# A change to a kernel

A Trainium2 kernel in raw Bass. Each change is traced through the code before it is run; then its result is given, and at the end why.

## The inputs

From the reference program:

~~~python
kernel_name = 'mk_recurrent_d1_jaxref_r4_dee1c3'
_drawn_inputs = setup_inputs
def setup_inputs(seed: int=0):
    np.random.seed(seed)
    _w = jnp.asarray
    def _L0_attn_setup():
        import jax, jax.numpy as jnp
        import numpy as np
        B, S, H = (4, 512, 512)
        key = jax.random.key(seed)
        k1, k2, k3 = jax.random.split(key, 3)
        xav_qkv = float(np.sqrt(6.0 / (H + 3 * H)))
        xav_out = float(np.sqrt(6.0 / (H + H)))
        return {'hidden_states': jax.random.normal(k1, (B, S, H), dtype=jnp.float32), 'w_qkv': jax.random.uniform(k2, (3 * H, H), minval=-xav_qkv, maxval=xav_qkv, dtype=jnp.float32), 'b_qkv': jnp.zeros((3 * H,), dtype=jnp.float32), 'w_out': jax.random.uniform(k3, (H, H), minval=-xav_out, maxval=xav_out, dtype=jnp.float32), 'b_out': jnp.zeros((H,), dtype=jnp.float32)}
    _L0_attn_in = _L0_attn_setup()
    def _L0_ffn_setup():
        import jax, jax.numpy as jnp
        import numpy as np
        TOP_K = 2
        EPS = 1e-06
        key = jax.random.key(seed)
        ks = jax.random.split(key, 5)
        B, S, D, E = (4, 512, 512, 8)
        sd = 1.0 / np.sqrt(D)
        return {'x': jax.random.normal(ks[0], (B, S, D), jnp.float32), 'router_w': jax.random.normal(ks[1], (D, E), jnp.float32) * sd, 'router_b': jnp.zeros((E,), jnp.float32), 'expert_w': jax.random.normal(ks[2], (E, D, D), jnp.float32) * sd, 'expert_b': jnp.zeros((E, D), jnp.float32), 'proj_w': jax.random.normal(ks[3], (D, D), jnp.float32) * sd, 'proj_b': jnp.zeros((D,), jnp.float32), 'norm_w': jnp.ones((D,), jnp.float32)}
    _L0_ffn_in = _L0_ffn_setup()
    _d = {'L0_attn_hidden_states': _L0_attn_in['hidden_states'], 'L0_attn_w_qkv': _L0_attn_in['w_qkv'], 'L0_attn_b_qkv': _L0_attn_in['b_qkv'], 'L0_attn_w_out': _L0_attn_in['w_out'], 'L0_attn_b_out': _L0_attn_in['b_out'], 'L0_ffn_router_w': _L0_ffn_in['router_w'], 'L0_ffn_router_b': _L0_ffn_in['router_b'], 'L0_ffn_expert_w': _L0_ffn_in['expert_w'], 'L0_ffn_expert_b': _L0_ffn_in['expert_b'], 'L0_ffn_proj_w': _L0_ffn_in['proj_w'], 'L0_ffn_proj_b': _L0_ffn_in['proj_b'], 'L0_ffn_norm_w': _L0_ffn_in['norm_w']}
    _x0 = _d['L0_attn_hidden_states']
    _d['L0_attn_hidden_states'] = jax.random.normal(jax.random.fold_in(jax.random.key(seed), 1), (2, 1024, 512), dtype=_x0.dtype)
    del _x0
    return _d
def setup_inputs(seed=0):
    import zlib
    import numpy as np
    out = dict(_drawn_inputs(seed))
    spreads = {'L0_attn_b_qkv': (0.0, 0.1),
     'L0_attn_b_out': (0.0, 0.1),
     'L0_ffn_router_b': (0.0, 0.446),
     'L0_ffn_expert_b': (0.0, 0.8),
     'L0_ffn_proj_b': (0.0, 0.387),
     'L0_ffn_norm_w': (1.0, 0.2)}
    factors = {}
    for name, (base, spread) in spreads.items():
        noise = np.random.default_rng([zlib.crc32(name.encode()), seed]).standard_normal(out[name].shape)
        drawn = base * np.exp(spread * noise) if base else spread * noise
        out[name] = jnp.asarray(drawn.astype(out[name].dtype))
    for name, factor in factors.items():
        out[name] = (out[name] * factor).astype(out[name].dtype)
    return out
~~~

## The kernel

This version passes the check below. Parts that the changes do not touch are left out, as marked.

~~~python
from contextlib import ExitStack
import concourse.bass as bass
from concourse import mybir
P = 128
F32 = mybir.dt.float32
F32R = mybir.dt.float32r
I32 = mybir.dt.int32
ALU = mybir.AluOpType
ACT = mybir.ActivationFunctionType
AX = mybir.AxisListType
ds = bass.ds
LN_EPS = 1e-5
RMS_EPS = 1e-6
RSQRT_SEED = float(0x5F3759DF)
class Chain:
    def __init__(self, eng, sem):
        self.eng, self.sem, self.base, self.k, self.total = eng, sem, 0, 0, 0
# ... lines 18 to 21 left out
    def enter(self, turn, steps):
        self.total = self.base + self.k
        self.base, self.k, self.steps = self.total + turn * steps, 0, steps
    def leave(self, turns):
        assert self.k == self.steps, (self.k, self.steps)
        self.base, self.k = self.total + turns * self.steps, 0
def gated_attention_moe(nc, x, w_qkv, b_qkv, w_out_t, b_out, router_w, router_b,
                        expert_w, expert_b, proj_w, proj_b, norm_w, out):
    B, S, D = x.shape
    E = router_w.shape[1]
    T = B * S
    KC = D // P
    G = T // P
    GB = S // P
    QB = 4
    NB = GB // QB
    NP = E + 2
    SLOT_TILES = 2 * T // P + E
    R, RY = 4, 8
    SPLITS = (0, 1, 2, E - 1, 3, 4, 5, 6, E)
    EARLY = 4
    SCALE = float(D) ** -0.5
    assert D == KC * P == 512 and GB % QB == 0 and SLOT_TILES % 2 == 0
    x_v = x.rearrange("b (t p) h -> b p t h", p=P)
    x_g = x.rearrange("b (t p) h -> (b t) p h", p=P)
    out_g = out.rearrange("b (t p) h -> (b t) p h", p=P)
    wqkv_v = w_qkv.rearrange("(w c p) h -> w p c h", w=3, p=P)
    wout_v = w_out_t.rearrange("(c p) n -> p c n", p=P)
# ... lines 50 to 52 left out
    s_d = nc.dram_tensor("s_scratch", (T, D), F32).ap()
# ... lines 54 to 56 left out
    s_g = s_d.rearrange("(g p) h -> g p h", p=P)
    y_g = y_d.rearrange("(g p) h -> g p h", p=P)
    with ExitStack() as ctx:
        def sb(name, shape, dt=F32, stack=ctx):
            return stack.enter_context(nc.sbuf_tensor(name, shape, dt))
        def sem(name):
            return ctx.enter_context(nc.semaphore(name))
        def sems(name, n):
            return [sem(f"{name}{i}") for i in range(n)]
        ident = sb("ident", [P, P])
        ones = sb("ones", [P, P])
# ... lines 68 to 73 left out
        bcols = sb("bcols", [P, 3, KC])
        tb = sb("tb", [P, KC])
        stats = sb("stats", [P, GB, 6])
# ... lines 77 to 80 left out
        rw = sb("rw", [P, KC, NP])
        rw_hl = sb("rw_hl", [P, KC, 2, NP], F32R)
        rb_bc = sb("rb_bc", [P, NP])
        sbias = sb("sbias", [P, D])
# ... lines 85 to 97 left out
        xb = sb("xb", [P, GB, D])
        wraw = xb[:, :, :].rearrange("p (a c) n -> p a c n", a=2)
        xn = sb("xn", [P, 2, D])
        with ExitStack() as a:
# ... lines 102 to 114 left out
            prob = sb("prob", [P, S], F32, a)
            so = sb("so", [P, 2, D], F32, a)
        with ExitStack() as a:
            raw = [sb(f"raw_{n}", [P, KC, D], F32, a) for n in ("q", "k", "v", "o")]
        with ExitStack() as a:
            sb("raw_qk", [P, 2, KC, D], F32, a)
            xb1 = sb("xb1", [P, GB, D], F32, a)
        xbs = (xb, xb1)
        assert B == 2 and GB == 2 * KC
        with ExitStack() as a:
            W = sb("W", [P, E, 2, KC, D], F32R, a)
            bias_e = sb("bias_e", [P, E, D], F32, a)
# ... lines 127 to 130 left out
        with ExitStack() as a:
            xf = sb("xf", [P, G - R, D], F32, a)
            sf = sb("sf", [P, G - R, D], F32, a)
            yy = sb("yy", [P, G, D], F32, a)
            y1 = sb("y1", [P, RY, D], F32, a)
            y2 = sb("y2", [P, RY, D], F32, a)
            comb = sb("comb", [P, R, D], F32, a)
# ... lines 138 to 143 left out
        x_at = lambda g: xb[:, g, :] if g < R else xf[:, g - R, :]
        s_at = lambda g: xb[:, R + g, :] if g < R else sf[:, g - R, :]
        rows = (xn[:, 0, :], xn[:, 1, :], xg[:, 0, :], xg[:, 1, :])
# ... lines 147 to 152 stand in the diff
            starts = sb("starts", [P, 2, 2 * E], F32, a)
            slots = sb("slots", [P, SLOT_TILES, E], F32, a)
# ... lines 155 to 162 stand in the diff
        fold = sem("fold")
        fold_h = sem("fold_h")
# ... lines 165 to 170 stand in the diff
        xn_st = sems("xn_st", 2)
        t_done = sem("t_done")
# ... lines 173 to 182 left out
        ab_read = sem("ab_read")
        s_done = sem("s_done")
# ... lines 185 to 189 left out
        so_st = sems("so_st", 2)
# ... lines 191 to 197 left out
        we_in = sems("we_in", 2)
        wr_in = sems("wr_in", 2)
# ... lines 200 to 203 left out
        be_in = sem("be_in")
        ix_in = sem("ix_in")
        xg_in = sems("xg_in", 4)
# ... lines 207 to 210 left out
        y_st = sems("y_st", 2)
        fin_x = sems("fin_x", G // R)
        fin_s = sems("fin_s", G // R)
# ... lines 214 to 216 left out
        y_in = sems("y_in", RY)
        y1_done = sem("y1_done")
        c_done = sem("c_done")
# ... lines 220 to 223 left out
        sq_d = sem("sq_d")
        z_done = sem("z_done")
# ... lines 226 to 238 stand in the diff
            return (we_in[k % 2], 16 * (k // 2 + 1)) if k < BY_POOL else (wr_in[k % 2], 16 * ((k - BY_POOL) // 2 + 1))
        def load_raw(eng, k):
            e = SPLITS[k]
            eng.dma_start(wraw[:, k % 2, :, :], expert_v[e] if e < E else proj_v).then_inc(raw_in(k)[0], 16)
        def halves(m):
            k, c = EARLY + m // 2, slice(m % 2 * KC // 2, (m % 2 + 1) * KC // 2)
# ... lines 245 to 247 left out
        def rsqrt(eng, link, r, v, t):
            link(eng.tensor_scalar(r.bitcast(I32), v.bitcast(I32), -0.5, RSQRT_SEED, ALU.mult, ALU.add))
            for _ in range(3):
                link(eng.tensor_tensor(t, r, r, ALU.mult))
                link(eng.tensor_tensor(t, t, v, ALU.mult))
                link(eng.tensor_scalar(t, t, -0.5, 1.5, ALU.mult, ALU.add))
                link(eng.tensor_tensor(r, r, t, ALU.mult))
        @block.sync
# ... lines 256 to 269 stand in the diff
            for b in range(B):
                with sp.Fori(0, GB // 2) as i:
                    for h in range(2):
# ... lines 273 to 283 stand in the diff
                    .then_inc(y_st[h], 16)
            for i in range(PEEL):
# ... lines 286 to 298 stand in the diff
                .then_inc(vec2_in, 16)
            for n in range(1, G // R):
                w, at = slice(R * n, R * n + R), slice(R * n - R, R * n)
                if n > 1:
                    sp.wait_ge(c_done, R * (n - 1))
                sp.dma_start(xf[:, at, :], x_all[:, w, :]).then_inc(fin_x[n], 16)
# ... lines 305 to 311 stand in the diff
                sp.wait_ge(xn_st[q], 8 * G)
                sp.wait_ge(y_st[q], 8 * SLOT_TILES)
        @block.gpsimd
        def _(pool):
            link = Chain(pool, pl)
            pool.memset(ones[:, :], 1.0).then_inc(const, 1)
            link(pool.memset(ident[:, :], 0.0))
            pool.affine_select(out=ident[:, :], in_=ident[:, :], compare_op=ALU.not_equal, fill=1.0,
                               base=0, pattern=[[-1, P]], channel_multiplier=1).then_inc(const, 1)
            pool.wait_ge(const, 1)
            pool.affine_select(out=tri[:, :], in_=ones[:, :], compare_op=ALU.is_gt, fill=0.0,
                               base=0, pattern=[[1, P]], channel_multiplier=-1).then_inc(const, 1)
            pool.iota(rank8[:, :, :], [[0, G], [-1, E]], base=E, channel_multiplier=0,
                      allow_small_or_imprecise_dtypes=True).then_inc(const, 1)
            pool.iota(thr[:, :, :], [[0, E], [P, G]], base=0, channel_multiplier=0,
                      allow_small_or_imprecise_dtypes=True).then_inc(const, 1)
            pool.iota(slot_i[:, :, :], [[1, SLOT_TILES], [0, E]], base=0, channel_multiplier=0,
                      allow_small_or_imprecise_dtypes=True).then_inc(const, 1)
# ... lines 330 to 342 stand in the diff
            pool.wait_ge(routed, 1)
            pool.wait_ge(zero_out, 16)
# ... lines 345 to 348 left out
            def early_low(k):
                e = SPLITS[k]
                pool.wait_ge(e_hi, k + 1)
                pool.tensor_tensor(W[:, e, 1, :, :], wraw[:, k % 2, :, :], W[:, e, 0, :, :], ALU.subtract)\
# ... lines 353 to 362 stand in the diff
                pool.indirect_dma_start(rows[q], None, xn_d,
                                        bass.IndirectOffsetOnAxis(idx[:, q:q + 1], 0)).then_inc(xg_in[q], 16)
            for q in range(2):
                pool.wait_ge(xn_st[q], 8 * G)
# ... lines 367 to 376 stand in the diff
            with pool.Fori(0, SLOT_TILES // 4 - 1) as i:
                link.enter(i, 4)
# ... lines 379 to 381 left out
            link.leave(SLOT_TILES // 4 - 1)
            for q in range(2):
                pool.wait_ge(y_st[q], 8 * SLOT_TILES)
            def gather_y(g, q):
                for n, y in enumerate((y1, y2)):
                    pool.indirect_dma_start(y[:, q, :], None, y_d,
# ... lines 388 to 418 stand in the diff
                nc.scalar.copy(dst, sc[:, (n % 4) // 2, n % 2, :]).then_inc(fold_h, 1)
            for n in range(KC):
                fold_high(n)
            for b in range(B):
                def hi(g, t, h):
                    act.wait_ge(t_done, g + 1)
                    nc.scalar.copy(st_h[:, h, :, :], tp[:, h, :, :]).then_inc(hi_done, 1)
                    act.wait_ge(hi_done, g + 1)
                    nc.scalar.copy(xt_h[:, :, ds(t * P, P)], st_h[:, h, :, :]).then_inc(xh_done, 1)
                def v_hi(g, t, h):
                    act.wait_ge(ab_full, 24 * b + t + 1)
                    nc.scalar.copy(v_h[:, ds(t, 1), :].rearrange("p a n -> p (a n)"), ab[:, h, :]).then_inc(ab_hi, 1)
# ... lines 431 to 433 left out
                with act.Fori(0, GB // 2 - 1) as i:
                    for h in range(2):
                        v_hi(g0 + 2 * i + h, 2 * i + h, h)
# ... lines 437 to 448 stand in the diff
                    act.wait_ge(*raw_in(k))
                    nc.scalar.copy(W[:, e, 0, :, :], wraw[:, k % 2, :, :]).then_inc(e_hi, 1)
                def attention_block(i, route_here=False, tail=False):
                    for c in range(KC):
                        act.wait_ge(ab_full, 24 * b + 8 + 8 * i + c + 1)
                        nc.scalar.activation(t_h[:, c, :], ab[:, c % 2, :], ACT.Identity, bias=tb[:, c:c + 1])\
                            .then_inc(ab_hi, 1)
                    def pt_split(j):
                        act.wait_ge(ptr_done, 1 + g0 + QB * i + j + 1)
                        nc.scalar.copy(pt_h[:, j % 2, :, :], tp[:, :, :, :].rearrange("p a c n -> p (a c) n"))\
                            .then_inc(pt_hi, 1)
                    for j in range(QB):
# ... lines 461 to 464 left out
                        act.wait_ge(mx, g0 + QB * i + j + 1)
                        act.wait_ge(ptr_done, g0 + QB * i + j + 1)
# ... lines 467 to 480 left out
            def g_split(i, h):
                act.wait_ge(g_t, i + 1)
                nc.scalar.copy(st_h[:, h, :, :], tp[:, h, :, :]).then_inc(g_hi, 1)
            def silu(i, h):
                act.wait_ge(ab_read, 2 + 24 * B + i + 1)
                nc.scalar.activation(yt[:, h, :], yt[:, h, :], ACT.Silu).then_inc(silu_d, 1)
            def w_high(m):
                k, whole, high, _ = halves(m)
                act.wait_ge(*raw_in(k))
                nc.scalar.copy(high, whole).then_inc(w_hi, 1)
            def load_next(k):
                act.wait_ge(w_lo, 2 * (k - 1 - EARLY))
                load_raw(act, k)
            act.wait_ge(s_done, G)
# ... lines 495 to 498 left out
            act.wait_ge(ab_full, 24 * B)
# ... lines 500 to 518 left out
            def normalise(g):
                act.wait_ge(fin_x[g // R], 16)
                nc.scalar.activation(yy[:, g, :], x_at(g), ACT.Identity, bias=shift[:, g:g + 1],
                                     scale=rstd[:, g:g + 1]).then_inc(xn_back, 1)
            def c_split(g):
                act.wait_ge(c_t, g + 1)
                nc.scalar.copy(st_h[:, g % 2, :, :], tp[:, g % 2, :, :]).then_inc(c_hi, 1)
            def squares(g):
                act.wait_ge(ab_read, 2 + 24 * B + SLOT_TILES + g + 1)
# ... lines 528 to 534 stand in the diff
            act.wait_ge(vec2_in, 32)
            nc.scalar.copy(pb_h[:, :], pb[:, :]).then_inc(pb_hi, 1)
# ... lines 537 to 541 left out
        def _(dve):
            link = Chain(dve, dv)
# ... lines 544 to 562 stand in the diff
                ve, vo = stats[:, :, 2], stats[:, :, 5]
                m, r = mean[:, g0:g0 + GB], rstd[:, g0:g0 + GB]
# ... lines 565 to 567 left out
                link(vec.tensor_tensor(v, ve, vo, ALU.add))
                link(vec.tensor_scalar(a, a, 0.25, LN_EPS, ALU.mult, ALU.add))
                link(vec.scalar_tensor_tensor(v, v, 1.0 / D, a, ALU.mult, ALU.add))
                link(vec.tensor_tensor(m, me, mo, ALU.add))
# ... lines 572 to 574 left out
            def normalise(b, t, h, first=False):
                g = GB * b + t
                if not first:
                    dve.wait_ge(t_done, g - 1)
                    dve.wait_ge(xn_st[h], 8 * (g - h))
                vec.tensor_scalar(xn[:, h, :], xbs[b][:, ds(t, 1), :].rearrange("p a n -> p (a n)"),
                                  mean[:, ds(g, 1)], rstd[:, ds(g, 1)], ALU.subtract, ALU.mult).then_inc(xn_ready, 1)
            def lo(b, t, h):
# ... lines 583 to 586 left out
                vec.tensor_copy(xt_l[:, :, ds(t * P, P)], st_l[:, h, :, :]).then_inc(xl_done, 1)
            def read_logits(b):
# ... lines 589 to 591 left out
                link(vec.tensor_reduce(L, two.rearrange("p (t a n) -> p t n a", t=GB, a=2), AX.X, ALU.add))
                link(vec.tensor_tensor(L, L, rb_bc[:, :].unsqueeze(1).to_broadcast([P, GB, NP]), ALU.add))
                dve.sem_inc(lg_read, 1)
            def v_lo(b, t, h):
                dve.wait_ge(ab_hi, 16 * b + t + 1)
                vec.tensor_tensor(v_l[:, ds(t, 1), :].rearrange("p a n -> p (a n)"), ab[:, h, :],
                                  v_h[:, ds(t, 1), :].rearrange("p a n -> p (a n)"), ALU.subtract).then_inc(ab_read, 1)
            def fold_low(n):
                dve.wait_ge(fold_h, n + 1)
# ... lines 601 to 615 stand in the diff
                wide = lambda n: route[:, n, :, :]
                per_token = lambda v: v.unsqueeze(2).to_broadcast([P, G, E])
                def best(values, top, last, onehot):
# ... lines 619 to 621 left out
                    link(vec.tensor_reduce(last, wide(0), AX.X, ALU.max))
                    link(vec.tensor_tensor(onehot, rank8[:, :, :], per_token(last), ALU.is_equal))
                best(L, row(0), row(1), wide(1))
                link(vec.scalar_tensor_tensor(wide(2), wide(1), -3e38, L, ALU.mult, ALU.add))
                best(wide(2), row(2), row(1), wide(3))
                vec.tensor_tensor(wide(4), wide(1), wide(3), ALU.add).then_inc(a_done, 1)
# ... lines 628 to 652 left out
                n_tiles, first = small[:, 8, 0:E], small[:, 11, 0:E]
# ... lines 654 to 670 left out
                link(vec.tensor_tensor(wide(7), wide(7), wide(5), ALU.add))
                for onehot, pos in ((wide(1), pos1), (wide(3), pos2)):
                    link(vec.tensor_tensor(wide(8), wide(7), onehot, ALU.mult))
                    link(vec.tensor_reduce(row(1), wide(8), AX.X, ALU.add))
                    link(vec.tensor_copy(pos[:, :], row(1)))
                    at, cell = row(2).bitcast(I32), (cell1 if pos is pos1 else cell2)
                    link(vec.tensor_scalar(at, pos[:, :], P - 1, None, ALU.bitwise_and))
                    link(vec.tensor_scalar(cell[:, :], pos[:, :], P.bit_length() - 1, None, ALU.logical_shift_right))
                    link(vec.scalar_tensor_tensor(cell[:, :], at, float(SLOT_TILES), cell[:, :], ALU.mult, ALU.add))
# ... lines 680 to 685 left out
            batch_stats(0)
            normalise(0, 0, 0, True)
# ... lines 688 to 694 stand in the diff
                with dve.Fori(0, GB // 2 - 1) as i:
                    for h in range(2):
# ... lines 697 to 702 left out
                    v_lo(b, GB - 2 + h, h)
                if b + 1 < B:
# ... lines 705 to 710 stand in the diff
                    normalise(b + 1, 1, 1)
                    fold_low(KC + 3)
                    read_logits(b)
                def attention_block(i, routing=None, tail=False):
# ... lines 715 to 717 left out
                    for c in range(KC):
                        dve.wait_ge(ab_hi, 16 * b + 8 + KC * i + c + 1)
                        vec.scalar_tensor_tensor(t_l[:, c, :], ab[:, c % 2, :], tb[:, c:c + 1], t_h[:, c, :],
                                                 ALU.add, ALU.subtract).then_inc(ab_read, 1)
# ... lines 722 to 724 left out
                    def row_max(j):
                        n = g0 + QB * i + j
                        key = logits[:, ds(n, 1), E:E + 1].rearrange("p a n -> p (a n)")
                        dve.wait_ge(s_done, n + 1)
# ... lines 729 to 732 left out
                    def pt_low(j):
                        dve.wait_ge(pt_hi, g0 + QB * i + j + 1)
                        vec.tensor_tensor(pt_l[:, j % 2, :, :], tp[:, :, :, :].rearrange("p a c n -> p (a c) n"),
                                          pt_h[:, j % 2, :, :], ALU.subtract).then_inc(pt_lo, 1)
                    def attn_out(j):
                        dve.wait_ge(ab_full, 24 * b + 8 + 8 * i + 4 + j + 1)
                        link(vec.reciprocal(small[:, 4 + j, 3:4], small[:, 4 + j, 2:3]))
                        dve.wait_ge(so_st[j % 2], 8 * g0 + 32 * i + 16 * (j // 2) + 16)
                        vec.scalar_tensor_tensor(so[:, j % 2, :], ab[:, j % 2, :], small[:, 4 + j, 3:4], sbias[:, :],
                                                 ALU.mult, ALU.add).then_inc(ab_read, 1)
# ... lines 743 to 776 left out
            def add_bias(i, h, first=False):
                e = dve.value_load(texp[0:1, ds(i, 1)], min_val=0, max_val=E - 1)
                dve.wait_ge(ab_full, 24 * B + i + 1)
                if not first:
                    dve.wait_ge(y_st[h], 8 * (i - h))
                vec.tensor_tensor(yt[:, h, :], ab[:, h, :], bias_e[:, ds(e, 1), :].rearrange("p a n -> p (a n)"),
                                  ALU.add).then_inc(ab_read, 1)
            g_low(0, 0)
            for i in range(PEEL):
                g_low(i + 1, (i + 1) % 2)
                if i == 0:
                    for q in range(2):
                        dve.wait_ge(so_st[q], 16 + 8 * G)
                    dve.wait_ge(be_in, 16)
# ... lines 791 to 800 left out
            def combine(g):
                q = g % RY
                dve.wait_ge(y1_done, g + 1)
                vec.scalar_tensor_tensor(comb[:, g % R, :], y2[:, q, :], w2[:, g:g + 1], y1[:, q, :],
                                         ALU.mult, ALU.add).then_inc(c_done, 1)
# ... lines 806 to 809 left out
            def add_product(g):
                dve.wait_ge(xn_back, g + 1)
                dve.wait_ge(ab_full, 24 * B + SLOT_TILES + g + 1)
                vec.tensor_tensor(yy[:, g, :], ab[:, g % 2, :], yy[:, g, :], ALU.add).then_inc(ab_read, 1)
            def weigh(g):
                dve.wait_ge(sq_d, g + 1)
                vec.tensor_tensor(yy[:, g, :], yy[:, g, :], nrm_bc[:, :], ALU.mult).then_inc(z_done, 1)
            def times_s(g):
# ... lines 818 to 823 stand in the diff
            for step in range(-1, G + LAG):
                for lag, do in ((-1, combine), (0, c_low), (1, add_product), (LAG, times_s), (2, weigh)):
# ... lines 826 to 828 left out
        def _(pe):
# ... lines 830 to 833 left out
            def transpose_tile(src, h):
                for c in range(KC):
# ... lines 836 to 862 stand in the diff
                    pe.wait_ge(xn_ready, g + 1)
                    if not first:
                        pe.wait_ge(lo_done, g - 1)
                    transpose_tile(xn[:, h, :], h).then_inc(t_done, 1)
                def tile_product(g, t, h):
                    pe.wait_ge(lo_done, g + 1)
                    pe.wait_ge(ab_read, 24 * b + t + 1)
                    for c in range(KC):
                        last = product(ab[:, h, :], st_h[:, h, c, :], st_l[:, h, c, :],
                                       nw_h[:, c, :], nw_l[:, c, :], c == 0, c == KC - 1)
# ... lines 873 to 881 stand in the diff
                with pe.Fori(1, GB // 2 - 1) as i:
                    for h in range(2):
                        turn(g0 + 2 * i + h + 1, 1 - h)
                        tile_product(g0 + 2 * i + h, 2 * i + h, h)
# ... lines 886 to 892 stand in the diff
                for m in range(2):
                    keys = slice(m * 512, (m + 1) * 512)
                    logits_t = tp[:, m, :, :].rearrange("p c n -> p (c n)")
                    for c in range(KC):
                        both = rw_hl[:, c, :, :].rearrange("p a n -> p (a n)")
                        last = nc.tensor.matmul(logits_t[0:2 * NP, :], both, xt_h[:, c, keys], start=(c == 0),
# ... lines 899 to 905 left out
                last.then_inc(rt_done, 1)
                def turn_logits():
                    pe.wait_ge(lt_out, b + 1)
                    for t in range(GB):
                        last = nc.tensor.transpose(tp[:, 0, :, :].rearrange("p c n -> p (c n)")[:, 2 * NP * t:2 * NP * (t + 1)],
# ... lines 911 to 917 stand in the diff
                    pe.wait_ge(a_done, 1)
                    chosen = route[:, 4, :, :].rearrange("p g e -> p (g e)")
                    for m, w in enumerate((tri, ones)):
# ... lines 921 to 927 stand in the diff
                        a = g0 + QB * i + j
                        pe.wait_ge(exp_done, a + 1)
                        for c in range(KC):
                            if j == 0:
                                pe.wait_ge(ab_read, use + 2 + c + 1)
                            for m in range(2):
                                last = product(sc[:, j % 2, m, :], t_h[:, c, j * P:(j + 1) * P],
# ... lines 935 to 937 left out
                        last.then_inc(s_done, 1)
                    def turn_probs(j):
                        a = g0 + QB * i + j
                        pe.wait_ge(exp_done, a + 3)
                        pe.wait_ge(pt_lo, a + 1)
                        transpose_tile(prob[:, 0:KC * P], 0)
                        transpose_tile(prob[:, KC * P:2 * KC * P], 1).then_inc(ptr_done, 1)
                    def attend(j):
                        a = g0 + QB * i + j
                        pe.wait_ge(pt_lo, a + 2)
                        pe.wait_ge(ab_read, use + KC + j + 1)
                        for c in range(GB):
                            last = product(ab[:, j % 2, :], pt_h[:, j % 2, c, :], pt_l[:, j % 2, c, :],
                                           v_h[:, c, :], v_l[:, c, :], c == 0, c == GB - 1)
                        last.then_inc(ab_full, 1)
                    for n in range(KC):
                        pe.wait_ge(ab_read, use + n + 1)
                        for c in range(KC):
                            w = slice(n * P, (n + 1) * P)
                            q = ds(i * (QB * P), QB * P)
                            last = product(ab[:, n % 2, :], mw_h[:, c, w], mw_l[:, c, w], xt_h[:, c, q], xt_l[:, c, q],
                                           c == 0, c == KC - 1)
                        last.then_inc(ab_full, 1)
# ... lines 961 to 991 left out
            def expert(i, h):
                e = pe.value_load(texp[0:1, ds(i, 1)], min_val=0, max_val=E - 1)
                pe.wait_ge(g_lo, i + 1)
                pe.wait_ge(ab_read, 24 * B + i + 1)
                for c in range(KC):
                    rh = W[:, ds(e, 1), 0, c, :].rearrange("p a n -> p (a n)")
                    rl = W[:, ds(e, 1), 1, c, :].rearrange("p a n -> p (a n)")
                    last = product(ab[:, h, :], st_h[:, h, c, :], st_l[:, h, c, :], rh, rl, c == 0, c == KC - 1)
                last.then_inc(ab_full, 1)
# ... lines 1001 to 1003 left out
            for i in range(PEEL):
                turn_rows(i + 1, (i + 1) % 4, (i + 1) // 4, i == 0)
                if i == 0:
                    pe.wait_ge(e_lo, EARLY)
                elif i in SPLITS[EARLY:]:
                    pe.wait_ge(w_lo, 2 * (SPLITS.index(i) + 1 - EARLY))
# ... lines 1010 to 1018 left out
            def turn_comb(g):
                pe.wait_ge(c_done, g + 1)
# ... lines 1021 to 1023 left out
            def project(g):
# ... lines 1025 to 1029 left out
                for c in range(KC):
                    last = product(ab[:, h, :], st_h[:, h, c, :], st_l[:, h, c, :],
# ... lines 1032 to 1042 left out
def kernel(**inputs):
# ... lines 1044 to 1048 left out
    D = x.shape[-1]
# ... lines 1050 to 1070 left out
~~~

## The check

Each version is built for the chip and then run in the instruction-level simulator with its race detector on. The run must end, and the outputs must be finite and agree with the reference within bounds. A version can fail by a data race, a semaphore race, a deadlock, NaN or inf, wrong values, a read of memory that it has not written, or a refusal by the build. The simulator fills memory that was never written with NaN and refuses most reads of bytes that still belong to an earlier tile.

## Change 1, to the kernel above

~~~diff
--- before.py
+++ after.py
@@ -147,6 +147,7 @@
         bvb = prob[:, 0:KC * P].rearrange("p (c n) -> p c n", c=KC)
         bo_bc = so[:, 0, :]
         prod = so[:, 1, 0:KC]
+        bias_rows = prob[0:1, 0:2 * D]
         with ExitStack() as a:
             route = sb("route", [P, 10, G, E], F32, a)
             padded = sb("padded", [P, 2, 2 * G, E], F32, a)
@@ -155,8 +156,10 @@
         sc = ctx.enter_context(nc.psum_tensor("sc", [P, 2, 2, 512], F32))
         tp = ctx.enter_context(nc.psum_tensor("tp", [P, 2, KC, P], F32))
         ab = ctx.enter_context(nc.psum_tensor("ab", [P, 2, D], F32))
-        w_in = sems("w_in", 4)
+        vo_in = sems("vo_in", KC)
+        qk_in = sems("qk_in", 2)
         vec_in = sem("vec_in")
+        rw_in = sem("rw_in")
         x_in = sems("x_in", 2)
         const = sem("const")
         zero_out = sem("zero_out")
@@ -165,6 +168,7 @@
         fold_l = sem("fold_l")
         pre = sem("pre")
         vecs = sem("vecs")
+        rows_out = sem("rows_out")
         pre_done = sem("pre_done")
         dv = sem("dv")
         xn_ready = sem("xn_ready")
@@ -226,13 +230,15 @@
         r_done = sem("r_done")
         g_done = sem("g_done")
         m_done = sem("m_done")
-        o_done = sem("o_done")
+        o_done = sems("o_done", 2)
         o_st = sem("o_st")
         cnt_read = sem("cnt_read")
         block = ctx.enter_context(nc.Block())
         BY_POOL = 6
         LATE = 2 * (len(SPLITS) - EARLY)
         AHEAD = 4
+        RMS = ((0, 4), (4, 8), (8, 12), (12, 14), (14, 16))
+        assert G == 16
         LAG = 8
         PEEL = E
         def raw_in(k):
@@ -256,14 +262,15 @@
         def _(sp):
             sp.sem_inc(so_st[0], 16)
             sp.sem_inc(so_st[1], 16)
-            for n in (2, 3):
-                sp.dma_start(raw[n][:, :, :], wqkv_v[n] if n < 3 else wout_v).then_inc(w_in[n], 16)
+            for c in range(KC):
+                sp.dma_start(raw[2][:, c, :], wqkv_v[2][:, c, :]).then_inc(vo_in[c], 16)
+                sp.dma_start(raw[3][:, c, :], wout_v[:, c, :]).then_inc(vo_in[c], 16)
             for h in range(2):
                 sp.dma_start(xb[:, h * GB // 2:(h + 1) * GB // 2, :], x_v[0][:, h * GB // 2:(h + 1) * GB // 2, :])\
                     .then_inc(x_in[h], 16)
             for n in (0, 1):
-                sp.dma_start(raw[n][:, :, :], wqkv_v[n]).then_inc(w_in[n], 16)
-            sp.wait_ge(vecs, 1)
+                sp.dma_start(raw[n][:, :, :], wqkv_v[n]).then_inc(qk_in[n], 16)
+            sp.wait_ge(pre_done, 1)
             for h in range(2):
                 sp.dma_start(xb1[:, h * GB // 2:(h + 1) * GB // 2, :], x_v[1][:, h * GB // 2:(h + 1) * GB // 2, :])\
                     .then_inc(x_in[h], 16)
@@ -273,11 +280,20 @@
                         sp.wait_ge(xn_ready, GB * b + 2 * i + h + 1)
                         sp.dma_start(xn_g[ds(GB * b + 2 * i + h, 1), :, :].rearrange("a p n -> p (a n)"),
                                      xn[:, h, :]).then_inc(xn_st[h], 16)
-                with sp.Fori(0, NB) as i:
+                def store_out(i, j):
+                    sp.wait_ge(ab_read, 2 + 24 * b + 8 + 8 * i + 4 + j + 1)
+                    sp.dma_start(s_g[ds(GB * b + QB * i + j, 1), :, :].rearrange("a p n -> p (a n)"),
+                                 so[:, j % 2, :]).then_inc(so_st[j % 2], 16)
+                with sp.Fori(0, NB if b + 1 < B else NB - 1) as i:
                     for j in range(QB):
-                        sp.wait_ge(ab_read, 2 + 24 * b + 8 + 8 * i + 4 + j + 1)
-                        sp.dma_start(s_g[ds(GB * b + QB * i + j, 1), :, :].rearrange("a p n -> p (a n)"),
-                                     so[:, j % 2, :]).then_inc(so_st[j % 2], 16)
+                        store_out(i, j)
+            for j in range(QB):
+                if j == 1:
+                    sp.wait_ge(s_done, G)
+                    sp.dma_start(bias_e[:, :, :].rearrange("p e f -> p (e f)"),
+                                 expert_b.rearrange("e f -> (e f)").rearrange("(a n) -> a n", a=1)
+                                 .to_broadcast([P, E * D])).then_inc(be_in, 16)
+                store_out(NB - 1, j)
             def store_y(i, h):
                 sp.wait_ge(silu_d, i + 1)
                 sp.dma_start(y_g[ds(i, 1), :, :].rearrange("a p n -> p (a n)"), yt[:, h, :])\
@@ -286,13 +302,13 @@
                 store_y(i, i % 2)
             x_all, s_all = (v.rearrange("g p n -> p g n") for v in (x_g, s_g))
             sp.wait_ge(w_lo, LATE)
-            for q in range(2):
-                sp.wait_ge(so_st[q], 16 + 8 * G)
             sp.dma_start(xb[:, 0:R, :], x_all[:, 0:R, :]).then_inc(fin_x[0], 16)
-            sp.dma_start(xb[:, R:2 * R, :], s_all[:, 0:R, :]).then_inc(fin_s[0], 16)
             with sp.Fori(PEEL // 2, SLOT_TILES // 2) as i:
                 for h in range(2):
                     store_y(2 * i + h, h)
+            for q in range(2):
+                sp.wait_ge(so_st[q], 16 + 8 * G)
+            sp.dma_start(xb[:, R:2 * R, :], s_all[:, 0:R, :]).then_inc(fin_s[0], 16)
             sp.wait_ge(ab_full, 24 * B + SLOT_TILES)
             sp.dma_start(pb[:, :], proj_b.rearrange("(a n) -> a n", a=1)).then_inc(vec2_in, 16)
             sp.dma_start(nrm_bc[:, :], norm_w.rearrange("(a n) -> a n", a=1).to_broadcast([P, D]))\
@@ -305,7 +321,7 @@
                 sp.wait_ge(c_done, R * (n - 1) + 2)
                 sp.dma_start(sf[:, at, :], s_all[:, w, :]).then_inc(fin_s[n], 16)
             for g in range(G):
-                sp.wait_ge(o_done, g + 1)
+                sp.wait_ge(o_done[g % 2], g // 2 + 1)
                 sp.dma_start(out_g[g], yy[:, g, :]).then_inc(o_st, 16)
             sp.wait_ge(o_st, 16 * G)
             for q in range(2):
@@ -330,13 +346,11 @@
             pool.iota(ids[:, :], [[P, G]], base=0, channel_multiplier=1).then_inc(const, 1)
             link(pool.memset(zeros[:, :], 0))
             pool.dma_start(tab_d.rearrange("(p i) a -> p (i a)", p=P), zeros[:, :]).then_inc(zero_out, 16)
-            pool.dma_start(bcols[:, :, :], b_qkv).then_inc(vec_in, 16)
-            pool.dma_start(bo_bc, b_out.rearrange("(a n) -> a n", a=1).to_broadcast([P, D])).then_inc(vec_in, 16)
             link(pool.memset(rw[:, :, :], 0.0))
             link(pool.memset(rb_bc[:, :], 0.0))
-            pool.dma_start(rw[:, :, 0:E], router_w.rearrange("(c p) e -> p c e", p=P)).then_inc(vec_in, 16)
+            pool.dma_start(rw[:, :, 0:E], router_w.rearrange("(c p) e -> p c e", p=P)).then_inc(rw_in, 16)
             pool.dma_start(rb_bc[:, 0:E], router_b.rearrange("(a n) -> a n", a=1).to_broadcast([P, E]))\
-                .then_inc(vec_in, 16)
+                .then_inc(rw_in, 16)
             pool.wait_ge(xn_ready, GB)
             for k in range(2):
                 load_raw(pool, k)
@@ -353,10 +367,11 @@
                     .then_inc(e_lo, 1)
                 pool.wait_ge(e_lo, k + 1)
                 load_raw(pool, k + 2)
-            for k in range(EARLY):
+            for k in range(2):
                 early_low(k)
             pool.wait_ge(scat, 32 * G)
             pool.dma_start(token[:, :], tab_d.rearrange("(p i) a -> p (i a)", p=P)).then_inc(ix_in, 16)
+            early_low(2)
             def gather(i, q):
                 link(pool.tensor_copy(idx[:, q:q + 1], token[:, ds(i, 1)]))
                 pool.nop(nofuse=True)
@@ -367,10 +382,7 @@
             pool.wait_ge(ix_in, 16)
             gather(0, 0)
             gather(1, 1)
-            pool.wait_ge(s_done, G)
-            pool.dma_start(bias_e[:, :, :].rearrange("p e f -> p (e f)"),
-                           expert_b.rearrange("e f -> (e f)").rearrange("(a n) -> a n", a=1)
-                           .to_broadcast([P, E * D])).then_inc(be_in, 16)
+            early_low(3)
             pool.wait_ge(ptr_done, 1 + G)
             gather(2, 2)
             gather(3, 3)
@@ -388,31 +400,30 @@
                                             bass.IndirectOffsetOnAxis((pos1, pos2)[n][:, g:g + 1], 0))\
                         .then_inc(y_in[q], 16)
             def inverse_rms(n):
-                w = slice(R * n, R * n + R)
-                pool.wait_ge(sq_d, R * n + R)
+                w = slice(*RMS[n])
+                pool.wait_ge(sq_d, w.stop)
                 link(pool.tensor_scalar(small[:, 1, w], small[:, 0, w], 1.0 / D, RMS_EPS, ALU.mult, ALU.add))
                 rsqrt(pool, link, small[:, 2, w], small[:, 1, w], small[:, 3, w])
                 pool.sem_inc(r_done, 1)
             def add_x(g):
                 pool.wait_ge(m_done, g + 1)
-                pool.tensor_tensor(yy[:, g, :], yy[:, g, :], x_at(g), ALU.add).then_inc(o_done, 1)
+                pool.tensor_tensor(yy[:, g, :], yy[:, g, :], x_at(g), ALU.add).then_inc(o_done[g % 2], 1)
             for g in range(G):
                 if g >= RY:
                     pool.wait_ge(c_done, g - RY + 1)
                 gather_y(g, g % RY)
                 if g == RY + R + 1:
                     inverse_rms(0)
-            for n in range(1, G // R):
-                for q in range(2):
-                    add_x(R * (n - 1) + q)
-                inverse_rms(n)
-                for q in range(2, R):
-                    add_x(R * (n - 1) + q)
-            for q in range(R):
-                add_x(G - R + q)
+            for g in range(G - 1):
+                for n in range(1, len(RMS)):
+                    if g == RMS[n][0] - 2:
+                        inverse_rms(n)
+                add_x(g)
         @block.scalar
         def _(act):
             act.sem_inc(exp_done, 2)
+            act.dma_start(bcols[:, :, :], b_qkv).then_inc(vec_in, 16)
+            act.dma_start(bo_bc, b_out.rearrange("(a n) -> a n", a=1).to_broadcast([P, D])).then_inc(vec_in, 16)
             def fold_high(n):
                 act.wait_ge(fold, n + 1)
                 dst = (nw_h if n < KC else mw_h)[:, n % KC, :]
@@ -437,12 +448,14 @@
                         hi(g0 + 2 * i + h + 2, 2 * i + h + 2, h)
                 for h in range(2):
                     v_hi(g0 + GB - 2 + h, GB - 2 + h, h)
+                if b == 0:
+                    act.wait_ge(vecs, 2)
+                    nc.scalar.copy(bias_rows, ab[0:1, :, :].rearrange("p a n -> p (a n)")).then_inc(rows_out, 1)
+                    for n in range(KC, 2 * KC):
+                        fold_high(n)
                 act.wait_ge(rt_done, b + 1)
                 nc.scalar.copy(prob[0:2 * NP, :], tp[0:2 * NP, :, :, :].rearrange("p a c n -> p (a c n)"))\
                     .then_inc(lt_out, 1)
-                if b == 0:
-                    for n in range(KC, 2 * KC):
-                        fold_high(n)
                 def early_high(k):
                     e = SPLITS[k]
                     act.wait_ge(routed, 1)
@@ -528,7 +541,7 @@
                 nc.scalar.activation(sq[:, g % 2, :], yy[:, g, :], ACT.Square,
                                      accum_out=small[:, 0, g:g + 1]).then_inc(sq_d, 1)
             def gate(g):
-                act.wait_ge(r_done, g // R + 1)
+                act.wait_ge(r_done, 1 + [a <= g < b for a, b in RMS].index(True))
                 act.wait_ge(z_done, g + 1)
                 nc.scalar.activation(yy[:, g, :], yy[:, g, :], ACT.Silu, scale=small[:, 2, g:g + 1])\
                     .then_inc(g_done, 1)
@@ -544,19 +557,17 @@
             vec = nc.vector
             dve.sem_inc(ab_read, 2)
             dve.sem_inc(pt_lo, 1)
-            dve.wait_ge(vec_in, 64)
-            dve.wait_ge(const, 7)
+            dve.wait_ge(vec_in, 32)
+            dve.wait_ge(const, 1)
             vec.tensor_tensor(prod, bcols[:, 0, :], bcols[:, 1, :], ALU.mult).then_inc(pre, 1)
             for c in range(KC):
                 vec.tensor_scalar(bvb[:, c, :], ones[:, :], bcols[:, 2, c:c + 1], None, ALU.mult).then_inc(pre, 1)
             def row_stats(b):
-                for h in range(2):
-                    dve.wait_ge(x_in[h], 16 * (b + 1))
-                    with dve.Fori(0, GB // 2) as t:
-                        link.enter(t, 1)
-                        link(vec.bn_stats(stats[:, ds(t + h * (GB // 2), 1), :].rearrange("p a s -> p (a s)"),
-                                          xbs[b][:, ds(t + h * (GB // 2), 1), :].rearrange("p a n -> p (a n)")))
-                    link.leave(GB // 2)
+                for t in range(GB):
+                    if t % (GB // 2) == 0:
+                        dve.wait_ge(x_in[t // (GB // 2)], 16 * (b + 1))
+                    last = vec.bn_stats(stats[:, t, :], xbs[b][:, t, :])
+                link(last)
             def batch_stats(b):
                 g0 = GB * b
                 me, mo = stats[:, :, 1], stats[:, :, 4]
@@ -601,15 +612,19 @@
                 h, l = (nw_h, nw_l) if n < KC else (mw_h, mw_l)
                 vec.tensor_tensor(l[:, n % KC, :], sc[:, (n % 4) // 2, n % 2, :], h[:, n % KC, :], ALU.subtract)\
                     .then_inc(fold_l, 1)
+            def fold_value_bias():
+                dve.wait_ge(vecs, 1)
+                vec.tensor_tensor(sbias[:, :], ab[:, 1, :], bo_bc, ALU.add).then_inc(pre_done, 1)
             def fold_biases():
-                dve.wait_ge(vecs, 1)
+                dve.wait_ge(rw_in, 32)
+                dve.wait_ge(const, 7)
+                dve.wait_ge(vecs, 3)
                 vec.tensor_copy(tb[:, :], ab[:, 0, 0:KC]).then_inc(pre_done, 1)
                 link(vec.tensor_copy(rw[:, :, E], ab[:, 0, KC:2 * KC]))
                 vec.tensor_reduce(rb_bc[:, E:E + 1], ab[:, 0, 2 * KC:3 * KC], AX.X, ALU.add).then_inc(pre_done, 1)
-                link(vec.tensor_tensor(sbias[:, :], ab[:, 1, :], bo_bc, ALU.add))
                 link(vec.tensor_copy(rw_hl[:, :, 0, :], rw[:, :, :]))
                 vec.tensor_tensor(rw_hl[:, :, 1, :], rw[:, :, :], rw_hl[:, :, 0, :], ALU.subtract).then_inc(pre_done, 1)
-                dve.wait_ge(pre_done, 3)
+                dve.wait_ge(pre_done, 4)
             def choose():
                 L = logits[:, :, 0:E]
                 row = lambda n: small[:, n, :]
@@ -688,7 +703,7 @@
             normalise(0, 1, 1, True)
             for n in range(KC):
                 fold_low(n)
-            fold_biases()
+            fold_value_bias()
             for b in range(B):
                 g0 = GB * b
                 lo(b, 0, 0)
@@ -705,6 +720,7 @@
                     row_stats(b + 1)
                     fold_low(KC)
                     fold_low(KC + 1)
+                    fold_biases()
                     batch_stats(b + 1)
                     fold_low(KC + 2)
                     normalise(b + 1, 0, 0)
@@ -818,6 +834,9 @@
                 dve.wait_ge(fin_s[g // R], 16)
                 dve.wait_ge(g_done, g + 1)
                 vec.tensor_tensor(yy[:, g, :], yy[:, g, :], s_at(g), ALU.mult).then_inc(m_done, 1)
+                if g == G - 1:
+                    dve.wait_ge(m_done, G)
+                    vec.tensor_tensor(yy[:, g, :], yy[:, g, :], x_at(g), ALU.add).then_inc(o_done[g % 2], 1)
             dve.wait_ge(pb_hi, 1)
             vec.tensor_tensor(pb_l[:, :], pb[:, :], pb_h[:, :], ALU.subtract).then_inc(pb_lo, 1)
             vec.tensor_copy(one_row[:, :], ones[0:1, :]).then_inc(pb_lo, 1)
@@ -836,27 +855,28 @@
                     last = nc.tensor.transpose(tp[:, h, c, :], src[:, c * P:(c + 1) * P], ident[:, :])
                 return last
             pe.sem_inc(ptr_done, 1)
-            def fold_weights(first, left, right):
-                for n in range(first, first + KC):
-                    for c in range(KC):
-                        last = nc.tensor.matmul(sc[:, (n % 4) // 2, n % 2, :], left[:, c, (n % KC) * P:(n % KC + 1) * P],
-                                                right[:, c, :], start=(c == 0), stop=(c == KC - 1))
-                    last.then_inc(fold, 1)
-            for n in (2, 3):
-                pe.wait_ge(w_in[n], 16)
-            fold_weights(0, raw[2], raw[3])
+            for c in range(KC):
+                pe.wait_ge(vo_in[c], 32)
+                for n in range(KC):
+                    last = nc.tensor.matmul(sc[:, n // 2, n % 2, :], raw[2][:, c, n * P:(n + 1) * P], raw[3][:, c, :],
+                                            start=(c == 0), stop=(c == KC - 1))
+                    if c == KC - 1:
+                        last.then_inc(fold, 1)
             pe.wait_ge(pre, 1 + KC)
-            for n in (0, 1):
-                pe.wait_ge(w_in[n], 16)
-            for m, (left, col) in enumerate(((raw[1], 0), (raw[0], 1))):
-                for n in range(KC):
-                    for c in range(KC):
-                        nc.tensor.matmul(ab[:, 0, m * KC + n:m * KC + n + 1], left[:, c, n * P:(n + 1) * P],
-                                         bcols[:, col, c:c + 1], start=(c == 0), stop=(c == KC - 1))
-            nc.tensor.matmul(ab[:, 0, 2 * KC:3 * KC], ones[:, :], prod, start=True, stop=True)
             for c in range(KC):
                 last = nc.tensor.matmul(ab[:, 1, :], bvb[:, c, :], raw[3][:, c, :], start=(c == 0), stop=(c == KC - 1))
             last.then_inc(vecs, 1)
+            def bias_products():
+                for m, right in enumerate((raw[1], raw[0])):
+                    for c in range(KC):
+                        last = nc.tensor.matmul(ab[0:1, m, :], bcols[:, m, c:c + 1], right[:, c, :],
+                                                start=(c == 0), stop=(c == KC - 1))
+                last.then_inc(vecs, 1)
+            def turn_biases():
+                pe.wait_ge(rows_out, 1)
+                for n in range(2 * KC):
+                    nc.tensor.transpose(ab[:, 0, n:n + 1], bias_rows[:, n * P:(n + 1) * P], ident[0:1, 0:1])
+                nc.tensor.matmul(ab[:, 0, 2 * KC:3 * KC], ones[:, :], prod, start=True, stop=True).then_inc(vecs, 1)
             for b in range(B):
                 g0 = GB * b
                 def turn(g, h, first=False):
@@ -873,9 +893,12 @@
                     last.then_inc(ab_full, 1)
                 if b:
                     pe.wait_ge(pt_lo, 1 + g0)
+                else:
+                    pe.wait_ge(const, 7)
                 turn(g0, 0, b == 0)
                 if b == 0:
                     pe.wait_ge(fold_l, KC)
+                    pe.wait_ge(pre_done, 1)
                 for h in range(2):
                     turn(g0 + h + 1, 1 - h, b == 0 and h == 0)
                     tile_product(g0 + h, h, h)
@@ -886,7 +909,19 @@
                 turn(g0 + GB - 1, 1)
                 for h in range(2):
                     tile_product(g0 + GB - 2 + h, GB - 2 + h, h)
-                pe.wait_ge(pre_done, 3)
+                pe.wait_ge(ab_read, 2 + 24 * b + GB)
+                if b == 0:
+                    for n in range(2):
+                        pe.wait_ge(qk_in[n], 16)
+                    bias_products()
+                    for n in range(KC):
+                        for c in range(KC):
+                            last = nc.tensor.matmul(sc[:, n // 2, n % 2, :], raw[0][:, c, n * P:(n + 1) * P],
+                                                    raw[1][:, c, :], start=(c == 0), stop=(c == KC - 1))
+                        last.then_inc(fold, 1)
+                        if n == 1:
+                            turn_biases()
+                    pe.wait_ge(pre_done, 4)
                 pe.wait_ge(lo_done, g0 + GB)
                 pe.wait_ge(xh_done, g0 + GB)
                 pe.wait_ge(xl_done, g0 + GB)
@@ -911,7 +946,6 @@
                                                    prob[0:2 * NP, t * P:(t + 1) * P], ident[0:2 * NP, 0:2 * NP])
                     last.then_inc(lt_back, 1)
                 if b == 0:
-                    fold_weights(KC, raw[0], raw[1])
                     turn_logits()
                     pe.wait_ge(fold_l, 2 * KC)
                 def count_chosen():
@@ -921,7 +955,6 @@
                         dst = tp[:, m, :, :].rearrange("p c n -> p (c n)")[:, 0:G * E]
                         last = nc.tensor.matmul(dst, w[:, :], chosen, start=True, stop=True)
                     last.then_inc(cnt, 1)
-                pe.wait_ge(ab_read, 2 + 24 * b + GB)
                 def attention_block(i, route_here=False):
                     use = 24 * b + 8 + 8 * i
                     def scores(j):
~~~

### Trace

1. Hunks in order.
 - `bias_rows` is a view of `prob`, partition 0, 1024 columns.
 - Semaphores: `w_in` becomes `vo_in` (4) and `qk_in` (2); `rw_in` and `rows_out` are new; `o_done` becomes a pair; `RMS` is a table of five groups.
 - SP: V/O weights are loaded per chunk; `xb1` waits `pre_done`; the last block of `so` stores is peeled around the `bias_e` load; `fin_s[0]` moves later; output stores wait `o_done[g % 2]`.
 - Pool: vector loads leave; `early_low` is spread among gathers; `inverse_rms` goes by `RMS`; `add_x` covers g = 0 to 14.
 - ACT: takes the `bcols` and `bo_bc` loads, copies `bias_rows`, folds earlier, and `gate` indexes `RMS`.
 - DVE: fewer starting waits, unrolled `row_stats`, split bias folding, and the addition for g = 15.
 - PE: c-outer first fold, bias rows then transposes in `ab`, second fold before the logits.

2. First fold. `vo_in[c]` receives two DMAs of 16 and PE waits 32, the full sum. With c outside n, four groups are open at once. Do their starts clear each other? `sc[:, n // 2, n % 2, :]` is 512 fp32, one 2 KiB bank for each n. The Trainium skill's PSUM page makes a start clear only its own bank, so the groups are independent. `fold` rises for n only at c = 3, and `fold_high(n)` reads that bank.

3. Starting data. DVE needs `bcols`, `bo_bc` (`vec_in` 32) and `ones` (`const` 1). The `ones` memset carries Pool's first `const` increment, and a linked memset stands before the next. DVE first touches `rw` and `rb_bc` in `fold_biases`, behind `rw_in` 32. PE first uses `ident` after `const` 7; the seven increments are ones, ident, tri, rank8, thr, slot_i and ids.

4. Reuse of raw V/O by `xb1`. SP now waits `pre_done` 1. That increment follows `vecs` 1, after PE's last reads of `raw[2]` and `raw[3]`. The first `tile_product` overwrites `ab` only after PE's own `pre_done` 1, so DVE's read of `ab[:, 1, :]` is covered.

5. Bias rows. PE waits `ab_read` 2+8 = 10 and writes `ab[0:1, m, :]`. m = 0 pairs bq with `raw[1]`, m = 1 pairs bk with `raw[0]`, as the old columns did. ACT waits `vecs` 2, copies 1024 values to `prob` and raises `rows_out`. Each transpose takes [1,128] with identity [1,1] to [128,1], columns 0 to 7; the product of `prod` fills 8 to 11. `bvb` shares `prob`, but its PE reads precede `vecs` 1. The later logits copy into `prob` waits `rt_done`, which follows the transposes in PE order.

6. Can that section deadlock? PE: bias products, folds 4 and 5, `rows_out`, transposes, folds 6 and 7, `pre_done` 4. ACT: `vecs` 2, `rows_out`, then folds. DVE: `fold_low(4)`, `fold_low(5)`, then `vecs` 3, raising `pre_done` 2, 3, 4. None needs a later item of another queue. PE waited `fold_l` 4 earlier, so the `sc` banks are free for the second fold.

7. `row_stats`. Only the eighth `bn_stats` is linked. VectorE is strict FIFO, so its completion covers the preceding seven writes, and `batch_stats` follows the link.

8. Peeled stores. After `store_out(1, 0)` SP waits `s_done` 16. Does the sixteenth score need `store_out(1, 1)`? `attn_out(3)` needs that store: so_st[1] ≥ 64+32+16+16 = 128, the seventh store plus the initial 16. The last score needs `exp_done` 16, which counts 2 initial plus 14 exponentials, so only exponentials up to j = 1. `attn_out(2)` needs only store 0. No cycle shows. `bias_e` keeps its `s_done` wait; its overlay layout is in left-out lines.

9. Pool's `early_low(2)` and `early_low(3)` keep `e_hi`, and `load_raw(k + 2)` still follows `e_lo`. Previously all four preceded the gathers; the delay adds no wait on a gather's result, since neither `gather` nor `early_low` waits for `xg_in`.

10. RMS groups. `inverse_rms` for n = 1, 2, 3, 4 runs before `add_x` 2, 6, 10, 12, with `sq_d` waits 8, 12, 14, 16. Group 4 needs `add_x(11)`, so `m_done` 12 at DVE step 19, whereas `times_s(14)` is at step 22; `add_product(15)` is at step 16. `gate(14)` waits `r_done` 5, `gate(12)` waits 4. The old grouping needed `sq_d` 16 even for `gate(12)`, so ACT must already place the squares ahead. This closes.

11. `o_done`. Even g = 0, 2, …, 14 all come from Pool: eight increments of `o_done[0]`. Odd g = 1, 3, …, 13 give seven Pool increments of `o_done[1]`. DVE gives another: `if g == G - 1:` … `.then_inc(o_done[g % 2], 1)` with 15 % 2 = 1. Thus `o_done[1]` has two producing engines. SP's wait for g = 13 is `sp.wait_ge(o_done[g % 2], g // 2 + 1)`, value 7. Can the DVE increment be one of those seven?

12. What precedes the DVE addition? It waits `m_done` 16, raised by DVE itself. `times_s(15)` waits `g_done` 16; `gate(15)` waits `r_done` 5 and `z_done` 16. `r_done` 5 comes from `inverse_rms(4)`, which Pool issues at g = 12 before `add_x(12)`. So the chain reaches Pool's `add_x(11)` and no further. Neither `add_x(12)` nor `add_x(13)` is waited on by DVE.

13. A permitted schedule follows. Pool finishes g = 1, 3, 5, 7, 9, 11, giving `o_done[1]` = 6, and raises `r_done` 5. ACT gates 14 and 15; DVE multiplies both and adds g = 15, giving 7, while Pool is still in `add_x(12)` or `add_x(13)`. SP passes g = 12 on `o_done[0]` ≥ 7, then passes g = 13 with value 7, though `add_x(13)` may be unfinished. SP's wait on `o_done[0]` orders `add_x(12)` and Pool's additions before it, not `add_x(13)`, and a Pool addition is slower than DVE's. Had DVE been ordered after `add_x(13)`, this would close; no printed line does so.

14. The bytes of g = 15 itself are safe: `add_x` stops at 14, and DVE waits its own `m_done` before reading `yy[:, 15, :]`. `x_at(15)` landed before ACT's `normalise(15)`, which DVE has waited for through `xn_back`. The moved `fin_s[0]` load stays behind both `so_st` totals and is awaited in `times_s`.

15. Weighing. The startup rearrangement closes on its semaphores, and the peeled store loop has no cycle. The one fault met is `o_done[1]`: Pool and DVE increments are unordered, and the wait for 7 can be met by either engine's. The missing order exists on every schedule, although the actual early pass depends on timing. A stale row or data race at `yy[:, 13, :]` would be its consequence. The forecast is that the race detector reports a semaphore race at the output stores.

Verdict before the run: it fails with a semaphore race (chance of passing: 8 in 100).

### Result

The version failed with a semaphore race.

~~~text
SemaphoreRace: SP (I-282) waits for semaphore $201 o_done1 >= 7, which can be met by Pool (I-820) (incremented it to 7) and also by DVE (I-2624) (incremented it to 8): on hardware the wait may pass after either.
~~~

## Trying a fix

Steps 11 to 13 found this: `o_done1` reaches 7 from Pool's `add_x(13)` and 8 from DVE's addition at g = 15, so SP's wait for 7 names no one producer. A repair can count each engine's additions on its own semaphore; the existing pair suffices.

~~~diff
--- before.py
+++ after.py
@@ -322,5 +322,5 @@
                 sp.dma_start(sf[:, at, :], s_all[:, w, :]).then_inc(fin_s[n], 16)
             for g in range(G):
-                sp.wait_ge(o_done[g % 2], g // 2 + 1)
+                sp.wait_ge(o_done[g // (G - 1)], g % (G - 1) + 1)
                 sp.dma_start(out_g[g], yy[:, g, :]).then_inc(o_st, 16)
             sp.wait_ge(o_st, 16 * G)
@@ -408,5 +408,5 @@
             def add_x(g):
                 pool.wait_ge(m_done, g + 1)
-                pool.tensor_tensor(yy[:, g, :], yy[:, g, :], x_at(g), ALU.add).then_inc(o_done[g % 2], 1)
+                pool.tensor_tensor(yy[:, g, :], yy[:, g, :], x_at(g), ALU.add).then_inc(o_done[0], 1)
             for g in range(G):
                 if g >= RY:
@@ -837,5 +837,5 @@
                 if g == G - 1:
                     dve.wait_ge(m_done, G)
-                    vec.tensor_tensor(yy[:, g, :], yy[:, g, :], x_at(g), ALU.add).then_inc(o_done[g % 2], 1)
+                    vec.tensor_tensor(yy[:, g, :], yy[:, g, :], x_at(g), ALU.add).then_inc(o_done[1], 1)
             dve.wait_ge(pb_hi, 1)
             vec.tensor_tensor(pb_l[:, :], pb[:, :], pb_h[:, :], ALU.subtract).then_inc(pb_lo, 1)
~~~

Pool raises `o_done[0]` for g = 0 to 14, and SP waits there for 1 to 15. DVE alone raises `o_done[1]`, and SP waits there for 1 at g = 15. The single Pool count matches the form that passed before the change, and no semaphore or wait on another queue is added. The remaining risk is a second fault in the startup or the peeled stores that this race hid; their printed waits show none. Chance of passing: 88 in 100.

The patched version passed the check.

The run confirms that one count per engine clears the race and that the rest of change 1 passes with it. It was not run on a chip. The patch cures the fault: every wait on `o_done` now has one producing engine, and no order is added. It gives up only the split by parity. A third semaphore for g = 15 would keep that split. No hunk was tested alone.

## Why change 1 failed

The rule comes from the message: a count that increments of two unordered engines can meet does not say which of them has completed, unless the wait counts both. Before the change, Pool alone raised the single `o_done`, in order of g, so each waited value named one addition.

A chip could be harmed: if DVE came first, SP could store `yy[:, 13, :]` before its addition of x had completed. No printed wait forbids this order; not run.

The trace in hindsight. The forecast was right, and steps 11 to 13 decide it. The failing run took Pool's increment first, so step 13's schedule is the alternative that the message allows, not the one seen. Step 8 rests on left-out lines for where `exp_done` rises and for the layout of `bias_e`. Step 9's gathers are printed, but it does not name the waits that the move adds: `early_low(2)` now stands behind `scat`, which left-out lines raise, and `early_low(3)` also behind `xn_st` and `ix_in`. The patched version keeps the startup, the peeled stores, the spread `early_low` calls and the `RMS` groups as change 1 wrote them, and they passed the check together.

To carry over. When one iteration of a loop moves to another engine but keeps incrementing the shared semaphore, check for every waited value whether the new engine's increment can arrive before the increment it was meant to count. If nothing orders them, give the moved iteration its own semaphore, or order its increment after the ones that the wait is meant to count.
